# A change to a kernel

A Trainium2 kernel in raw Bass. Each change is traced through the code before it is run; then its result is given, and at the end why.

## The inputs

From the reference program:

~~~python
kernel_name = 'mk_sandwich_d1_jaxref_r8_60c4e7'
~~~

The reference program's inputs, by name, type and shape:

~~~text
L0_attn_x: float32 [2, 1024, 128]
L0_attn_Wq: float32 [128, 1024]
L0_attn_Wk: float32 [128, 1024]
L0_attn_Wv: float32 [128, 1024]
L0_attn_Wo: float32 [1024, 128]
L0_attn_bo: float32 [128]
L0_attn_rel_pos_bias: float32 [16, 128]
L0_ffn_Wfc_s: float32 [128, 512]
L0_ffn_bfc_s: float32 [512]
L0_ffn_Wproj_s: float32 [512, 128]
L0_ffn_bproj_s: float32 [128]
L0_ffn_Wr: float32 [128, 8]
L0_ffn_Wfc: float32 [8, 128, 512]
L0_ffn_bfc: float32 [8, 512]
L0_ffn_Wproj: float32 [8, 512, 128]
L0_ffn_bproj: float32 [8, 128]
~~~

## The kernel

This version passes the check below. Parts that the changes do not touch are left out, as marked.

~~~python
from contextlib import ExitStack
import concourse.bass as bass
from concourse import mybir
def transformer_block(
    nc: bass.Bass,
    x: bass.AP,
    Wq: bass.AP,
    Wk: bass.AP,
    Wv: bass.AP,
    Wo: bass.AP,
    bo: bass.AP,
    rel_pos_bias: bass.AP,
    Wfc_s: bass.AP,
    bfc_s: bass.AP,
    Wproj_s: bass.AP,
    bproj_s: bass.AP,
    Wr: bass.AP,
    Wfc: bass.AP,
    bfc: bass.AP,
    Wproj: bass.AP,
    bproj: bass.AP,
    out: bass.AP,
):
    f32 = mybir.dt.float32
    f32r = mybir.dt.float32r
    ALU = mybir.AluOpType
    ACT = mybir.ActivationFunctionType
    AX = mybir.AxisListType.X
    P = 128
    B, T, D = x.shape
    H, R = rel_pos_bias.shape
    HD = Wq.shape[1]
    DH = HD // H
    NB = B * T // P
    QB = T // P
    GELU_EARLY = 1
    HI_BY_ACT = 3
    S = B * QB
    CH = 4
    W = CH * P
    NC = QB // CH
    E = Wr.shape[1]
    NE = E + 1
    HID = Wfc_s.shape[1]
    HB = HID // P
    NCH = NB // CH
    EPS = 1e-5
    MASKED = 1e30
    SCALE = -1.0 / DH
    assert (P, D, R, DH, B, NC) == (128, 128, 128, 64, 2, 2)
    LAG_PE = 2
    LAG_ACT = 2
    LAG_DVE = 2
    GROUPS = [1 if i < CH else 2 for i in range(QB)]
    G_UNIT = sum(GROUPS)
    G_HEAD = B * G_UNIT
    def group_of(s, g):
        return (s // QB) * G_UNIT + sum(GROUPS[: s % QB]) + g
    PV_SLOT = {}
    WO_SLOT = {}
    PV0 = [7, 8, 9, 9]
    PV1 = [11, 11, 11, 11, 13, 13, 13, 13]
    WO = [11, 15]
    QK = [0, 1]
# ... lines 65 to 69 left out
    QK_SLOT = {QK[0]: (0, 1, 0), QK[1]: (0, 1, 1), QB + QK[0]: (1, 0, 0), QB + QK[1]: (1, 0, 1)}
    TAIL = max(WO_SLOT) + 1
    NORMS = ([(0, CH * c) for c in range(NCH)] + [(n, QB * b) for b in range(B) for n in (1, 2)]
             + [(3, CH * c) for c in range(NCH)])
    norms_to = lambda n, lo: NORMS.index((n, lo)) + 1
    SHARED_USE = sorted([(s, "qk", n, b, half) for s, (n, b, half) in QK_SLOT.items()]
                        + [(s % S, "wo", -(s // S), b, c) for s, (b, c) in WO_SLOT.items()])
    assert len({u[0] for u in SHARED_USE}) == len(SHARED_USE)
    N_TURN = H * 2 * P // W
    v_dram = nc.dram_tensor("v_scratch", (B * T, HD), f32, kind="Internal").ap()
    gate_dram = nc.dram_tensor("gate_scratch", (E, B * T), f32, kind="Internal").ap()
    bias_dram = nc.dram_tensor("bias_scratch", (H, 3 * P), f32, kind="Internal").ap()
    ctx = ExitStack()
    with ctx:
        def sb(name, shape, dt=f32):
            return ctx.enter_context(nc.sbuf_tensor(name, shape, dt))
        def pb(name, shape):
            return ctx.enter_context(nc.psum_tensor(name, shape, f32))
        def sem(name):
            return ctx.enter_context(nc.semaphore(name))
# ... lines 90 to 120 left out
        var_eps = sb("var_eps", [P, NB])
        std = sb("std", [P, NB])
        newton = sb("newton", [P, NB])
        rstd = sb("rstd", [P, NB])
        wv_hi = pT_hi[1][:, 0:2, :].rearrange("p a b -> p (a b)")
        wv_lo = pT_lo[1][:, 0:2, :].rearrange("p a b -> p (a b)")
# ... lines 127 to 158 left out
        def scores_at(i):
            return P if i == CH else 0
        def scores_of(i):
            return score_ps[:, i * W:(i + 1) * W] if i < CH else score_ps[:, (i % 2) * T + scores_at(i):(i % 2 + 1) * T]
        def scores_before(i):
            banks_of = lambda j: {j} if j < CH else {2 * (j % 2), 2 * (j % 2) + 1}
            return max(j for j in range(i - QB, i) if banks_of(j % QB) & banks_of(i)) + 1
# ... lines 166 to 194 left out
        v_evac_dve = sem("v_evac_dve")
        v_stored = [sem(f"v_stored{r}") for r in range(4)]
        zeros_ready = sem("zeros_ready")
        wqk_hi_done = sem("wqk_hi_done")
# ... lines 199 to 253 left out
        def _(sp):
# ... lines 255 to 265 left out
            def store_v(t):
                sp.wait_ge(v_evac_act, t + 1)
                sp.wait_ge(v_evac_dve, t + 1)
                sp.dma_start(v_dram[t * P:(t + 1) * P, :], probs[t % 4][:]).then_inc(v_stored[t % 4], 16)
            def load_v(h, b):
                src = bass.AP(v_dram.tensor, h * DH + b * T * HD, [[HD, P], [P * HD, QB], [1, DH]])
                sp.dma_start(v_raw[b][:], src).then_inc(v_loaded[b], 16)
            def place_qk(h, b):
                sp.wait_ge(qk_lo, h * (2 * B) + 2 * b + 2)
                for part in range(2):
                    sp.dma_start(q_hl[b][part * DH:(part + 1) * DH, :].bitcast(f32),
                                 k_hl[b][0:DH, part, :].bitcast(f32)).then_inc(q_copied[b], 16)
                sp.wait_ge(q_copied[b], h * 32 + 32)
                sp.dma_start(k_hl[b][0:DH, :, :].bitcast(f32), k_hl[b][DH:P, :, :].bitcast(f32))\
                  .then_inc(k_copied[b], 16)
            def head(h, last=False):
                if not (isinstance(h, int) and h == 0):
                    sp.wait_ge(v_ready, h * B)
                load_v(h, 1)
                place_qk(h, 1)
                if not last:
                    sp.wait_ge(v_ready, h * B + 1)
                    load_v(h + 1, 0)
                    place_qk(h + 1, 0)
# ... lines 290 to 292 left out
            for r in range(4):
                sp.wait_ge(v_stored[r], 16 * (NB // 4))
            load_v(0, 0)
            head(0)
# ... lines 297 to 299 left out
            def load_expert(i, wf, wp):
                sp.dma_start(wfc_raw[i][:], wf).then_inc(moe_w_loaded[i], 16)
                sp.dma_start(wproj_raw[i][:], wp).then_inc(moe_w_loaded[i], 16)
            load_expert(0, Wfc_s, Wproj_s.rearrange("(k p) n -> p k n", p=P))
            load_expert(1, Wfc[0, :, :], Wproj[0, :, :].rearrange("(k p) n -> p k n", p=P))
            def expert_src(e):
                return (bass.AP(Wfc.tensor, (e - 1) * (D * HID), [[HID, P], [1, HID]]),
                        bass.AP(Wproj.tensor, (e - 1) * (D * HID), [[D, P], [P * D, HB], [1, D]]))
            def reload(e, i):
                sp.wait_ge(wproj_ready, e - 1)
                load_expert(i, *expert_src(e))
            def load_gates(e, i):
                if not (isinstance(e, int) and e <= 2):
                    sp.wait_ge(gated_ready, (e - 1) * NCH)
                sp.dma_start(gate_rows[i], bass.AP(gate_dram.tensor, (e - 1) * (B * T), [[0, P], [1, B * T]]))\
                  .then_inc(gates_loaded[i], 16)
            reload(2, 0)
            sp.wait_ge(gate_T_ready, 1)
            for j in range(CH):
                sp.dma_start(bass.AP(gate_dram.tensor, j * P, [[B * T, E], [W, NCH], [1, P]]),
                             gate_T[j * E:(j + 1) * E, :, :]).then_inc(gates_stored, 16)
            sp.wait_ge(gates_stored, 16 * CH)
            load_gates(1, 1)
            load_gates(2, 0)
            with sp.Fori(3, NE - 1, 2) as e:
                for i in range(2):
                    reload(e + i, 1 - i)
                    load_gates(e + i, 1 - i)
            for c in range(NCH):
                sp.wait_ge(result_ready, c + 1)
                sp.dma_start(out_blocks[:, CH * c:CH * (c + 1), :],
                             normed[:, CH * c:CH * (c + 1), :]).then_inc(result_stored, 16)
            sp.wait_ge(result_stored, 16 * NCH)
        @block.gpsimd
        def _(pool):
            own = [0]
            def then_wait(ins):
                own[0] += 1
                ins.then_inc(pool_done, 1)
                pool.wait_ge(pool_done, own[0])
            then_wait(pool.memset(ident[:], 0.0))
            pool.affine_select(out=ident[:], in_=ident[:], compare_op=ALU.not_equal, fill=1.0, base=0,
                               pattern=[[-1, P]], channel_multiplier=1).then_inc(ident_ready, 1)
            then_wait(pool.memset(exchange[:], 0.0))
            pool.affine_select(out=exchange[:], in_=exchange[:], compare_op=ALU.not_equal, fill=1.0,
                               base=1 - P, pattern=[[1, P]], channel_multiplier=1).then_inc(ident_ready, 1)
            def split_wqk(h):
                pool.sem_inc(pool_passed, 1)
                pool.tensor_copy(wqk_hi, wqk[:, h, :]).then_inc(wqk_hi_done, 1)
                pool.wait_ge(wqk_hi_done, h + 1)
                pool.sem_inc(pool_passed, 1)
                pool.tensor_tensor(wqk_lo, wqk[:, h, :], wqk_hi, ALU.subtract).then_inc(wqk_ready, 1)
            def take_bias(h, b):
                pool.sem_inc(pool_passed, 1)
                pool.tensor_copy(bias_b[b][:], bias_all[:, h, :]).then_inc(bias_ready, 1)
            def zero_pads():
                for c in range(NC):
                    for part in (pT_hi, pT_lo):
                        zero = part[c][:, CH * c + CH - 1, (CH - 2) * P:(CH - 1) * P]
                        pool.tensor_scalar(zero, ident[:], 0.0, None, ALU.mult).then_inc(zeros_ready, 1)
            def split_v(h, b):
                n = h * B + b
                pool.wait_ge(v_loaded[b], h * 16 + 16)
                pool.sem_inc(pool_passed, 1)
                pool.tensor_copy(v_hl[b][:, :, 0:DH], v_raw[b][:]).then_inc(v_hi_done, 1)
                pool.wait_ge(v_hi_done, n + 1)
                pool.tensor_tensor(v_hl[b][:, :, DH:2 * DH], v_raw[b][:], v_hl[b][:, :, 0:DH],
                                   ALU.subtract).then_inc(v_ready, 1)
            def add_head(h, b, c):
                n = h * (B * NC) + b * NC + c
                pool.wait_ge(wo_scaled, n + 1)
                if not (isinstance(n, int) and n == 0):
                    pool.wait_ge(acc_added, n)
                blocks = slice(QB * b + CH * c, QB * b + CH * (c + 1))
                pool.tensor_tensor(acc[:, blocks, :], acc[:, blocks, :],
                                   head_out[c][:].rearrange("p (t d) -> p t d", d=D), ALU.add)\
                    .then_inc(acc_added, 1)
            def slot(h, s, carried, last):
                if carried and s + S in WO_SLOT:
                    add_head(h - 1, *WO_SLOT[s + S])
                if s in WO_SLOT:
                    add_head(h, *WO_SLOT[s])
                if s == 1:
                    if carried:
                        pool.wait_ge(min_ready, h * S)
                    take_bias(h, 1)
                if s == 5:
                    pool.wait_ge(qk_psum, h * (2 * B) + 2 * B)
                    if not last:
                        split_wqk(h + 1)
                    if carried:
                        pool.wait_ge(oT_psum, h * (B * NC))
                    split_v(h, 1)
                if s == QB and not last:
                    pool.wait_ge(min_ready, h * S + QB)
                    take_bias(h + 1, 0)
                if s == QB + 5 and not last:
                    pool.wait_ge(oT_psum, h * (B * NC) + NC)
                    split_v(h + 1, 0)
            pool.wait_ge(wqk_loaded, 32)
            pool.wait_ge(wqk_scaled, 1)
            split_wqk(0)
            pool.wait_ge(wv_hi_done, 1)
            pool.tensor_tensor(wv_lo, wv[:], wv_hi, ALU.subtract).then_inc(wv_split, 1)
            zero_pads()
            pool.dma_start(acc[:], bass.AP(bo.tensor, 0, [[0, P], [0, NB], [1, D]])).then_inc(acc_started, 16)
            pool.dma_start(wr[:], Wr).then_inc(small_loaded, 16)
            for first_row, biases in ((0, bfc_s.rearrange("(k p) -> k p", p=P)),
                                      (HB, bfc.rearrange("e (k p) -> (e k) p", p=P)),
                                      (NE * HB, bproj_s.rearrange("(a n) -> a n", a=1)),
                                      (NE * HB + 1, bproj)):
                pool.dma_start(layer_bias[first_row:first_row + biases.shape[0], :], biases)\
                    .then_inc(small_loaded, 16)
            pool.wait_ge(bias_turned, N_TURN)
            take_bias(0, 0)
            pool.wait_ge(acc_started, 16)
            split_v(0, 0)
            for s in range(S):
                slot(0, s, False, False)
            with pool.Fori(1, H - 1) as h:
                for s in range(S):
                    slot(h, s, True, False)
            for s in range(S):
                slot(H - 1, s, True, True)
            def split_wfc(e, i):
                pool.wait_ge(moe_w_loaded[i], (e - i) * 16 + 32)
                if not (isinstance(e, int) and e < 2):
                    pool.wait_ge(fc_psum, (e - 1) * (NCH * HB))
                pool.sem_inc(pool_passed, 1)
                pool.tensor_copy(wfc_hi[i], wfc_raw[i][:]).then_inc(wfc_hi_done, 1)
                pool.wait_ge(wfc_hi_done, e + 1)
                pool.tensor_tensor(wfc_lo[i], wfc_raw[i][:], wfc_hi[i], ALU.subtract).then_inc(wfc_ready, 1)
            def split_wproj(e, i):
                if not (isinstance(e, int) and e < 2):
                    pool.wait_ge(moe_psum, (e - 1) * NCH)
                pool.sem_inc(pool_passed, 1)
                pool.tensor_copy(wproj_hi[i], wproj_raw[i][:]).then_inc(wproj_hi_done, 1)
                pool.wait_ge(wproj_hi_done, e + 1)
                pool.tensor_tensor(wproj_lo[i], wproj_raw[i][:], wproj_hi[i], ALU.subtract).then_inc(wproj_ready, 1)
            def add_expert(e, c):
                pool.wait_ge(gated_ready, e * NCH + c + 1)
                if not (isinstance(e, int) and e == 1):
                    pool.wait_ge(moe_added, (e - 2) * NCH + c + 1)
                cols = slice(c * W, (c + 1) * W)
                pool.sem_inc(pool_passed, 1)
                pool.tensor_tensor(acc_T[:, cols], acc_T[:, cols], gated[c % 2][:], ALU.add).then_inc(moe_added, 1)
            def expert(e, i):
                split_wfc(e + 1, i)
                add_expert(e, 0)
                split_wproj(e + 1, i)
                for c in range(1, NCH):
                    add_expert(e, c)
            pool.wait_ge(small_loaded, 16 * 5)
            then_wait(pool.tensor_copy(wr_hi, wr[:]))
            pool.tensor_tensor(wr_lo, wr[:], wr_hi, ALU.subtract).then_inc(wr_ready, 1)
            for s in range(S, TAIL):
                if s in WO_SLOT:
                    if WO_SLOT[s] == (B - 1, NC - 1):
                        pool.wait_ge(oT_psum, H * B * NC - 1)
                        split_wfc(0, 0)
                    add_head(H - 1, *WO_SLOT[s])
            split_wproj(0, 0)
            split_wfc(1, 1)
            split_wproj(1, 1)
            expert(1, 0)
            with pool.Fori(2, NE - 2, 2) as e:
                expert(e, 1)
                expert(e + 1, 0)
            for c in range(NCH):
                add_expert(NE - 1, c)
        @block.scalar
        def _(act):
            act.dma_start(rel[:], rel_pos_bias).then_inc(rel_loaded, 16)
            act.dma_start(wqk[:, :, 0:DH], Wq.rearrange("p (h d) -> p h d", h=H)).then_inc(wqk_loaded, 16)
            act.dma_start(wqk[:, :, DH:2 * DH], Wk.rearrange("p (h d) -> p h d", h=H)).then_inc(wqk_loaded, 16)
            act.dma_start(wv[:], Wv).then_inc(wv_loaded, 16)
            def root(n, lo, hi):
                act.wait_ge(var_ready, norms_to(n, lo))
                act.activation(std[:, lo:hi], var_eps[:, lo:hi], ACT.Sqrt).then_inc(std_ready, 1)
            def nT_evac(n, c):
                act.wait_ge(nT_psum, n * NCH + c + 1)
                act.activation(nT_hi[:, c * W:(c + 1) * W], trans_ps[c % 2][:], ACT.Copy)\
                   .then_inc(nT_hi_ready, 1)
            def split_qk_hi(h, b, half):
                act.wait_ge(qk_psum, h * (2 * B) + 2 * b + half + 1)
                if not (isinstance(h, int) and h == 0):
                    act.wait_ge(scores_ready, h * S + QB * b + QB - S)
                act.activation(k_hl[b][:, 0, half * W:(half + 1) * W], shared_ps[:], ACT.Copy).then_inc(qk_hi, 1)
            root(0, CH * 0, CH * 1)
            root(0, CH * 1, CH * 2)
            act.wait_ge(wqk_loaded, 32)
            act.activation(wqk[:, :, 0:DH], wqk[:, :, 0:DH], ACT.Copy, scale=SCALE).then_inc(wqk_scaled, 1)
            root(0, CH * 2, CH * 3)
            root(0, CH * 3, CH * 4)
            act.wait_ge(wv_loaded, 16)
            act.activation(wv_hi, wv[:], ACT.Copy).then_inc(wv_hi_done, 1)
            nT_evac(0, 0)
            nT_evac(0, 1)
            split_qk_hi(0, 0, 0)
            nT_evac(0, 2)
            split_qk_hi(0, 0, 1)
            nT_evac(0, 3)
            bias_flat = bias_all[:].rearrange("p h c -> p (h c)")
            for t in range(NB):
                act.wait_ge(v_psum, 2 * t + 1)
                if t >= 4:
                    act.wait_ge(v_stored[t % 4], 16 * (t // 4))
                act.activation(probs[t % 4][:, 0:W], banks[(2 * t) % 4], ACT.Copy).then_inc(v_evac_act, 1)
                n = t - (NB - N_TURN)
                if n >= 0:
                    act.wait_ge(bias_turn_psum, n + 1)
                    act.activation(bias_flat[:, n * W:(n + 1) * W], trans_ps[n % 2][:], ACT.Copy)\
                       .then_inc(bias_turned, 1)
            for r in range(4):
                act.wait_ge(v_stored[r], 16 * (NB // 4))
            def exp(h, s):
                n = P * (s % QB + 1)
                act.wait_ge(min_ready, h * S + s + 1)
                act.activation(probs[s % 4][:, 0:n], scores_of(s % QB)[:, 0:n], ACT.Exp,
                               bias=row_min[:, s:s + 1], scale=-1.0,
                               accum_out=row_sum[:, s:s + 1]).then_inc(probs_ready, 1)
            def split_hi(h, s):
                b, i = divmod(s, QB)
                c, q = divmod(i, CH)
                u = h * (B * NC) + b * NC + c
                if q == 0 and not (isinstance(u, int) and u < NC):
                    act.wait_ge(oT_psum, u - (NC - 1))
                for g in range(GROUPS[i]):
                    k = group_of(s, g)
                    m = min(CH, i + 1 - CH * g)
                    act.wait_ge(pT_psum, h * G_HEAD + k + 1)
                    act.activation(pT_hi[c][:, CH * g:CH * g + m, q * P:(q + 1) * P],
                                   trans_ps[k % 2][:, 0:m * P].rearrange("p (m q) -> p m q", q=P),
                                   ACT.Copy).then_inc(pT_hi_ready, 1)
            def copy_oT(h, b, c, j0, j1):
                if j1 < CH * (c + 1):
                    return
                act.wait_ge(oT_psum, h * (B * NC) + b * NC + c + 1)
                act.activation(oT[c][:], out_ps[:], ACT.Copy).then_inc(oT_ready, 1)
            def slot(h, s, carried, last):
                if s >= LAG_ACT:
                    split_hi(h, s - LAG_ACT)
                elif carried:
                    split_hi(h - 1, s - LAG_ACT + S)
                exp(h, s)
                if s in PV_SLOT:
                    copy_oT(h, *PV_SLOT[s])
                if carried and s + S in PV_SLOT:
                    copy_oT(h - 1, *PV_SLOT[s + S])
                if s in QK_SLOT:
                    nxt, b, half = QK_SLOT[s]
                    if not (nxt and last):
                        split_qk_hi(h + nxt, b, half)
            for s in range(S):
                slot(0, s, False, False)
            with act.Fori(1, H - 1) as h:
                for s in range(S):
                    slot(h, s, True, False)
            for s in range(S):
                slot(H - 1, s, True, True)
            def normalise_moe_in(b):
                act.wait_ge(offset_ready, b + 1)
                for t in range(QB * b, QB * (b + 1)):
                    act.activation(normed[:, t, :], x_sb[:, t, :], ACT.Identity, bias=offset[:, t:t + 1],
                                   scale=rstd[:, t:t + 1]).then_inc(moe_in_ready, 1)
            for s in range(S, TAIL):
                if s - LAG_ACT < S:
                    split_hi(H - 1, s - LAG_ACT)
                if s in PV_SLOT:
                    if s == max(PV_SLOT):
                        root(1, 0, QB)
                    copy_oT(H - 1, *PV_SLOT[s])
            root(2, 0, QB)
            normalise_moe_in(0)
            for c in range(NC):
                nT_evac(1, c)
            root(1, QB, NB)
            def hidden_units(e, c):
                def high(k):
                    act.wait_ge(hidden_ready, e * (NCH * HB) + c * HB + k + 1)
                    if k == 0 and not (isinstance(e, int) and e == 0 and c < 2):
                        act.wait_ge(moe_psum, e * NCH + c - 1)
                    act.sem_inc(act_passed, 1)
                    act.activation(hidden_hi[c % 2][k], hidden[c % 2][k], ACT.Copy).then_inc(hidden_hi_act, 1)
                for k in range(HB):
                    act.wait_ge(fc_psum, e * (NCH * HB) + c * HB + k + 1)
                    if not (isinstance(e, int) and e == 0 and c < 2):
                        act.wait_ge(hidden_lo_ready, e * (NCH * HB) + (c - 2) * HB + k + 1)
                    act.sem_inc(act_passed, 1)
                    act.activation(hidden[c % 2][k], banks[k], ACT.Gelu_apprx_tanh,
                                   bias=layer_bias_T[:, bass.ds(e * HB + k, 1)]).then_inc(hidden_ready, 1)
                    if 0 < k <= HI_BY_ACT:
                        high(k - 1)
            act.wait_ge(layer_bias_psum, 1)
            act.activation(layer_bias_T[:], shared_ps[:, 0:NE * HB + NE], ACT.Copy).then_inc(layer_bias_ready, 1)
            act.wait_ge(layer_bias_ready, 1)
            if GELU_EARLY:
                hidden_units(0, 0)
            root(2, QB, NB)
            normalise_moe_in(1)
            if not GELU_EARLY:
                hidden_units(0, 0)
            hidden_units(0, 1)
            for c in range(NC, NCH):
                nT_evac(1, c)
            act.wait_ge(logit_ready, 1)
            act.activation(rank[:], logit[:], ACT.Exp).then_inc(exp_ready, 1)
            hidden_units(0, 2)
            hidden_units(0, 3)
            with act.Fori(1, NE) as e:
                for c in range(NCH):
                    hidden_units(e, c)
            for c in range(NCH):
                root(3, CH * c, CH * (c + 1))
        @block.vector
        def _(dve):
            own = [0]
            def then_wait(ins):
                own[0] += 1
                ins.then_inc(dve_done, 1)
                dve.wait_ge(dve_done, own[0])
            dve.memset(bias_line[:, 0:P], 0.0)
            then_wait(dve.memset(bias_line[:, 2 * P:3 * P], MASKED))
            dve.wait_ge(rel_loaded, 16)
            then_wait(dve.tensor_scalar(bias_line[:, P:2 * P], rel[:], rel[:, 0:1], SCALE,
                                        ALU.subtract, ALU.mult))
            def moments(src, lo, hi, first=0):
                for t in range(lo, hi):
                    last = dve.bn_stats(stats[:, t, :], src[:, t - first, :])
                then_wait(last)
                for t in range(lo, hi):
                    last = dve.bn_aggr(mv[:, t, :], stats[:, t, :])
                then_wait(last)
                dve.tensor_scalar(var_eps[:, lo:hi], mv[:, lo:hi, 1], EPS, None, ALU.add).then_inc(var_ready, 1)
            def inverse_std(n, lo, hi):
                r, v, t = rstd[:, lo:hi], var_eps[:, lo:hi], newton[:, lo:hi]
                dve.wait_ge(std_ready, norms_to(n, lo))
                then_wait(dve.reciprocal(r, std[:, lo:hi]))
                then_wait(dve.tensor_tensor(t, r, r, ALU.mult))
                then_wait(dve.scalar_tensor_tensor(out=t, in0=t, scalar=-0.5, in1=v, op0=ALU.mult, op1=ALU.mult))
                then_wait(dve.scalar_tensor_tensor(out=r, in0=t, scalar=1.5, in1=r, op0=ALU.add, op1=ALU.mult))
            def normalise(dst, src, lo, hi, first=0):
                for t in range(lo, hi):
                    last = dve.tensor_scalar(dst[:, t, :], src[:, t - first, :], mv[:, t, 0:1], rstd[:, t:t + 1],
                                             ALU.subtract, ALU.mult)
                return last
            def nT_evac(n, c):
                dve.wait_ge(nT_hi_ready, n * NCH + c + 1)
                dve.tensor_tensor(nT_lo[:, c * W:(c + 1) * W], trans_ps[c % 2][:],
                                  nT_hi[:, c * W:(c + 1) * W], ALU.subtract).then_inc(nT_ready, 1)
            def split_qk_lo(h, b, half):
                cols = slice(half * W, (half + 1) * W)
                dve.wait_ge(qk_hi, h * (2 * B) + 2 * b + half + 1)
                dve.tensor_tensor(k_hl[b][:, 1, cols], shared_ps[:], k_hl[b][:, 0, cols],
                                  ALU.subtract).then_inc(qk_lo, 1)
            for c in range(NCH):
                dve.wait_ge(x_loaded[c], 16)
                moments(x_sb, CH * c, CH * (c + 1))
            for c in range(NCH):
                inverse_std(0, CH * c, CH * (c + 1))
                normalise(normed, x_sb, CH * c, CH * (c + 1)).then_inc(normed_ready, 1)
                if c:
                    nT_evac(0, c - 1)
                if c >= 2:
                    split_qk_lo(0, 0, c - 2)
            nT_evac(0, NCH - 1)
            for t in range(NB):
                dve.wait_ge(v_psum, 2 * t + 2)
                if t >= 4:
                    dve.wait_ge(v_stored[t % 4], 16 * (t // 4))
                dve.tensor_copy(probs[t % 4][:, W:2 * W], banks[(2 * t + 1) % 4]).then_inc(v_evac_dve, 1)
            def row_minimum(h, s):
                b, i = divmod(s, QB)
                ps = scores_of(i)
                n, near = P * (i + 1), min(2 * P, P * (i + 1))
                dve.wait_ge(scores_ready, h * S + s + 1)
                if i == 0:
                    dve.wait_ge(bias_ready, h * B + b + 1)
                start = 3e38
                if i >= 2:
                    dve.tensor_reduce(far_min[:, s:s + 1], ps[:, 0:n - near], AX, ALU.min)\
                       .then_inc(far_ready, 1)
                    dve.wait_ge(far_ready, h * (B * (QB - 2)) + b * (QB - 2) + i - 1)
                    start = far_min[:, s:s + 1]
                dve.sem_inc(dve_passed, 1)
                dve.tensor_tensor_reduce(out=ps[:, n - near:n], in0=ps[:, n - near:n],
                                         in1=bias_b[b][:, 2 * P - near:2 * P], scale=1.0, scalar=start,
                                         op0=ALU.add, op1=ALU.min,
                                         accum_out=row_min[:, s:s + 1]).then_inc(min_ready, 1)
            def split_lo(h, s):
                b, i = divmod(s, QB)
                c, q = divmod(i, CH)
                for g in range(GROUPS[i]):
                    k = group_of(s, g)
                    m = min(CH, i + 1 - CH * g)
                    dst = (slice(None), slice(CH * g, CH * g + m), slice(q * P, (q + 1) * P))
                    dve.wait_ge(pT_hi_ready, h * G_HEAD + k + 1)
                    dve.tensor_tensor(pT_lo[c][dst], trans_ps[k % 2][:, 0:m * P].rearrange("p (m q) -> p m q", q=P),
                                      pT_hi[c][dst], ALU.subtract).then_inc(pT_ready, 1)
            def invert_sums(h, b, c, j0, j1):
                if j0 > 0:
                    return
                s = QB * b + CH * c
                dve.wait_ge(probs_ready, h * S + s + CH)
                dve.reciprocal(row_inv[:, s:s + CH], row_sum[:, s:s + CH]).then_inc(inv_ready, 1)
            def scale_head(h, b, c):
                n = h * (B * NC) + b * NC + c
                dve.wait_ge(wo_psum, n + 1)
                dve.wait_ge(inv_ready, n + 1)
                if not (isinstance(n, int) and n < NC):
                    dve.wait_ge(acc_added, n - (NC - 1))
                blocks = slice(QB * b + CH * c, QB * b + CH * (c + 1))
                dve.tensor_tensor(head_out[c][:].rearrange("p (t d) -> p t d", d=D),
                                  shared_ps[:].rearrange("p (t d) -> p t d", d=D),
                                  row_inv[:, blocks].unsqueeze(2).broadcast_to([P, CH, D]),
                                  ALU.mult).then_inc(wo_scaled, 1)
            def slot(h, s, carried, last):
                row_minimum(h, s)
                if s >= LAG_DVE:
                    split_lo(h, s - LAG_DVE)
                elif carried:
                    split_lo(h - 1, s - LAG_DVE + S)
                for slots, do in ((PV_SLOT, invert_sums), (WO_SLOT, scale_head)):
                    if s in slots:
                        do(h, *slots[s])
                    if carried and s + S in slots:
                        do(h - 1, *slots[s + S])
                if s in QK_SLOT:
                    nxt, b, half = QK_SLOT[s]
                    if not (nxt and last):
                        split_qk_lo(h + nxt, b, half)
            for s in range(S):
                slot(0, s, False, False)
            with dve.Fori(1, H - 1) as h:
                for s in range(S):
                    slot(h, s, True, False)
            for s in range(S):
                slot(H - 1, s, True, True)
            def add_normed(b):
                lo, hi = QB * b, QB * (b + 1)
                inverse_std(1, lo, hi)
                dve.tensor_tensor(shift[:, lo:hi], mv[:, lo:hi, 0], rstd[:, lo:hi], ALU.mult)
                for t in range(lo, hi):
                    last = dve.scalar_tensor_tensor(out=x_sb[:, t, :], in0=acc[:, t, :],
                                                    scalar=rstd[:, t:t + 1], in1=x_sb[:, t, :],
                                                    op0=ALU.mult, op1=ALU.add)
                then_wait(last)
                moments(x_sb, lo, hi)
            def moe_in_scale(b):
                lo, hi = QB * b, QB * (b + 1)
                inverse_std(2, lo, hi)
                dve.scalar_tensor_tensor(out=offset[:, lo:hi], in0=mv[:, lo:hi, 0], scalar=-1.0,
                                         in1=rstd[:, lo:hi], op0=ALU.mult, op1=ALU.mult).then_inc(offset_ready, 1)
            for s in range(S, TAIL):
                if s - LAG_DVE < S:
                    split_lo(H - 1, s - LAG_DVE)
                if s in PV_SLOT:
                    invert_sums(H - 1, *PV_SLOT[s])
                if s == S + LAG_DVE - 1:
                    dve.wait_ge(acc_added, (H - 1) * B * NC + NC)
                    moments(acc, 0, QB)
                if s in WO_SLOT:
                    if s == max(WO_SLOT):
                        add_normed(0)
                    scale_head(H - 1, *WO_SLOT[s])
            moe_in_scale(0)
            dve.wait_ge(acc_added, H * B * NC)
            moments(acc, QB, NB)
            for c in range(NC):
                nT_evac(1, c)
            add_normed(1)
            moe_in_scale(1)
            def split_hidden(e, c):
                for k in range(HB):
                    raw, hi, lo = (a[c % 2][k] for a in (hidden, hidden_hi, hidden_lo))
                    if k == 0 and not (isinstance(e, int) and e == 0 and c < 2):
                        dve.wait_ge(moe_psum, e * NCH + c - 1)
                    if k < HI_BY_ACT:
                        dve.wait_ge(hidden_hi_act, (e * NCH + c) * HI_BY_ACT + k + 1)
                    else:
                        dve.wait_ge(hidden_ready, e * (NCH * HB) + c * HB + k + 1)
                        dve.sem_inc(dve_passed, 1)
                        dve.tensor_copy(hi, raw).then_inc(hidden_hi_dve, 1)
                        dve.wait_ge(hidden_hi_dve, (e * NCH + c) * (HB - HI_BY_ACT) + k - HI_BY_ACT + 1)
                    dve.sem_inc(dve_passed, 1)
                    dve.tensor_tensor(lo, raw, hi, ALU.subtract).then_inc(hidden_lo_ready, 1)
            def gate_expert(e, c, i):
                cols = slice(c * W, (c + 1) * W)
                bias = layer_bias_T[:, bass.ds(NE * HB + e, 1)]
                dve.wait_ge(moe_psum, e * NCH + c + 1)
                if isinstance(e, int) and e == 0:
                    dve.tensor_scalar(acc_T[:, cols], trans_ps[c % 2][:], bias, None, ALU.add)\
                       .then_inc(gated_ready, 1)
                    return
                if c == 0:
                    dve.wait_ge(gates_loaded[i], (e + i) * 8)
                if not (isinstance(e, int) and e == 1 and c < 2):
                    dve.wait_ge(moe_added, (e - 1) * NCH + c - 1)
                dve.sem_inc(dve_passed, 1)
                dve.scalar_tensor_tensor(out=gated[c % 2][:], in0=trans_ps[c % 2][:], scalar=bias,
                                         in1=gate_rows[i][:, cols], op0=ALU.add, op1=ALU.mult)\
                   .then_inc(gated_ready, 1)
            dve.wait_ge(layer_bias_ready, 1)
            split_hidden(0, 0)
            for c in range(NC, NCH):
                nT_evac(1, c)
            split_hidden(0, 1)
            for k in range(E):
                last = dve.memset(order[:, k:k + 1], float(E - k))
            then_wait(last)
            dve.wait_ge(logit_psum, 1)
            parts = out_ps[:, 0:2 * NB * E].rearrange("p (t h e) -> p t h e", h=2, e=E)
            each = lambda a: a.unsqueeze(2).broadcast_to([P, NB, E])
            then_wait(dve.tensor_copy(logit[:], parts[:, :, 1, :]))
            then_wait(dve.tensor_tensor(logit[:], parts[:, :, 0, :], logit[:], ALU.add))
            then_wait(dve.tensor_reduce(top[0][:], logit[:], AX, ALU.max))
            dve.tensor_tensor(logit[:], logit[:], each(top[0][:]), ALU.subtract).then_inc(logit_ready, 1)
            dve.wait_ge(exp_ready, 1)
            prefer = order[:].unsqueeze(1).broadcast_to([P, NB, E])
            for i in range(2):
                then_wait(dve.tensor_reduce(top[i][:], rank[:], AX, ALU.max))
                then_wait(dve.tensor_tensor(pick[i][:], rank[:], each(top[i][:]), ALU.is_equal))
                then_wait(dve.tensor_tensor(pick[i][:], pick[i][:], prefer, ALU.mult))
                then_wait(dve.tensor_reduce(first[:], pick[i][:], AX, ALU.max))
                then_wait(dve.tensor_tensor(pick[i][:], pick[i][:], each(first[:]), ALU.is_equal))
                if i == 0:
                    then_wait(dve.scalar_tensor_tensor(
                        out=rank[:].rearrange("p t e -> p (t e)"), in0=pick[0][:].rearrange("p t e -> p (t e)"),
                        scalar=-2.0, in1=rank[:].rearrange("p t e -> p (t e)"), op0=ALU.mult, op1=ALU.add))
            then_wait(dve.tensor_tensor(first[:], top[0][:], top[1][:], ALU.add))
            then_wait(dve.reciprocal(first[:], first[:]))
            for i in range(2):
                then_wait(dve.tensor_tensor(top[i][:], top[i][:], first[:], ALU.mult))
                then_wait(dve.tensor_tensor(pick[i][:], pick[i][:], each(top[i][:]), ALU.mult))
            dve.tensor_tensor(gate[:], pick[0][:], pick[1][:], ALU.add).then_inc(gate_ready, 1)
            gate_expert(0, 0, 0)
            split_hidden(0, 2)
            gate_expert(0, 1, 0)
            dve.wait_ge(gate_T_psum, 1)
            dve.tensor_copy(gate_T, out_ps[0:CH * E, :].rearrange("p (c q) -> p c q", q=P))\
               .then_inc(gate_T_ready, 1)
            split_hidden(0, 3)
            gate_expert(0, 2, 0)
            for t in range(NB):
                dve.tensor_scalar(x_sb[:, t, :], x_sb[:, t, :], shift[:, t:t + 1], None, ALU.subtract)
            def expert(e, i, before):
                for c in range(NCH):
                    split_hidden(e, c)
                    if c:
                        gate_expert(e, c - 1, i)
                    else:
                        gate_expert(before, NCH - 1, 1 - i)
# ... lines 852 to 855 left out
            def out_moments(c):
                moe_out = (shared_ps, out_ps)[c % 2][:].rearrange("p (t d) -> p t d", d=D)
                blocks = slice(CH * c, CH * (c + 1))
                dve.wait_ge(moe_out_psum, c + 1)
                then_wait(dve.tensor_copy(normed[:, blocks, :], moe_out))
                moments(normed, CH * c, CH * (c + 1))
            def add_out(c):
                lo, hi = CH * c, CH * (c + 1)
                inverse_std(3, lo, hi)
                then_wait(normalise(normed, normed, lo, hi))
                dve.tensor_tensor(normed[:, lo:hi, :], normed[:, lo:hi, :], x_sb[:, lo:hi, :], ALU.add)\
                   .then_inc(result_ready, 1)
# ... lines 868 to 882 left out
        def _(pe):
            def three(dst, w_hi, w_lo, m_hi, m_lo, start=True, stop=True):
                pe.matmul(dst, w_hi, m_hi, start=start, stop=False)
                pe.matmul(dst, w_hi, m_lo, start=False, stop=False)
                return pe.matmul(dst, w_lo, m_hi, start=False, stop=stop)
            def transposes(n, c):
                if n:
                    pe.wait_ge(moe_in_ready, CH * (c + 1))
                else:
                    pe.wait_ge(normed_ready, c + 1)
                if n or c >= 2:
                    pe.wait_ge(nT_ready, n * NCH + c - 1)
                for j in range(CH):
                    last = pe.transpose(trans_ps[c % 2][:, j * P:(j + 1) * P], normed[:, CH * c + j, :], ident[:])
                last.then_inc(nT_psum, 1)
            def project_qk(h, b, half):
                pe.wait_ge(wqk_ready, h + 1)
                cols = slice(b * T + half * W, b * T + (half + 1) * W)
                three(shared_ps[:], wqk_hi, wqk_lo, nT_hi[:, cols], nT_lo[:, cols]).then_inc(qk_psum, 1)
            pe.wait_ge(ident_ready, 1)
# ... lines 903 to 911 left out
            for t in range(NB):
                if t % CH == 0:
                    pe.wait_ge(nT_ready, t // CH + 1)
                for half in range(2):
                    if t >= 2:
                        pe.wait_ge(v_evac_act if half == 0 else v_evac_dve, t - 1)
                    cols, rows = slice(half * W, (half + 1) * W), slice(t * P, (t + 1) * P)
                    three(banks[(2 * t + half) % 4], nT_hi[:, rows], nT_lo[:, rows],
                          wv_hi[:, cols], wv_lo[:, cols]).then_inc(v_psum, 1)
                n = t - (NB - N_TURN)
# ... lines 922 to 930 left out
            def wait_shared(h, s, last):
                uses = [u for u in SHARED_USE if u[0] < s and not (isinstance(h, int) and h == 0 and u[2] < 0)
                        and not (last and u[2] > 0)]
                if isinstance(h, int) and h == 0 and not uses:
                    pe.wait_ge(qk_lo, NC)
                    return
                _, kind, n, b, part = uses[-1] if uses else SHARED_USE[-1]
                n = h + n if uses else h - 1
                if kind == "qk":
                    pe.wait_ge(qk_lo, n * (2 * B) + 2 * b + part + 1)
                else:
                    pe.wait_ge(wo_scaled, n * (B * NC) + b * NC + part + 1)
            def scores(h, s):
                b, i = divmod(s, QB)
                if i == 0:
                    pe.wait_ge(k_copied[b], h * 16 + 16)
                if not (isinstance(h, int) and h == 0 and s < CH):
                    pe.wait_ge(probs_ready, h * S + s - i + scores_before(i))
                q = q_hl[b][:, i * P:(i + 1) * P]
# ... lines 950 to 957 left out
            def transpose_probs(h, s, g):
                i = s % QB
                k = group_of(s, g)
                if g == 0:
                    pe.wait_ge(probs_ready, h * S + s + 1)
                if not (isinstance(h, int) and h == 0 and k < 2):
                    pe.wait_ge(pT_ready, h * G_HEAD + k - 1)
                for j in range(CH * g, min(CH * (g + 1), i + 1)):
                    o = (j - CH * g) * P
                    last = pe.transpose(trans_ps[k % 2][:, o:o + P], probs[s % 4][:, j * P:(j + 1) * P], ident[:])
                last.then_inc(pT_psum, 1)
            def values(h, b, c, j0, j1):
                u = h * (B * NC) + b * NC + c
                nk = CH * (c + 1)
                if j0 == 0:
                    pe.wait_ge(pT_ready, h * G_HEAD + group_of(QB * b + CH * c + CH - 1, c) + 1)
                    if c == 0:
                        pe.wait_ge(v_ready, h * B + b + 1)
                    if isinstance(u, int) and u == 0:
                        pe.wait_ge(zeros_ready, 2 * NC)
                    else:
# ... lines 979 to 986 left out
            def project_out(h, b, c, j0, j1):
                if j0 == 0:
                    pe.wait_ge(oT_ready, h * (B * NC) + b * NC + c + 1)
                for j in range(j0, j1):
                    last = pe.matmul(shared_ps[:, j * P:(j + 1) * P], oT[c][:, j * P:(j + 1) * P],
                                     wo[:, h, :], start=True, stop=True)
                if j1 == CH:
                    last.then_inc(wo_psum, 1)
            def fillers(h, s, last):
                first = isinstance(h, int) and h == 0
                pieces = []
                for n, at in ((h - 1, s + S), (h, s)):
# ... lines 999 to 1007 left out
                if s in QK_SLOT:
                    nxt, b, half = QK_SLOT[s]
                    if not (nxt and last):
                        pieces.append(lambda: (wait_shared(h, s, last), project_qk(h + nxt, b, half)))
                return pieces
            def slot(h, s, carried, last):
                scores(h, s)
                pieces = fillers(h, s, last)
                n, t = (h, s - LAG_PE) if s >= LAG_PE else (h - 1, s - LAG_PE + S)
                if s >= LAG_PE or carried:
                    for g in range(GROUPS[t % QB]):
                        transpose_probs(n, t, g)
                        if pieces:
                            pieces.pop(0)()
                for piece in pieces:
                    piece()
# ... lines 1024 to 1043 left out
            def logits():
                pe.wait_ge(wr_ready, 1)
                pe.wait_ge(nT_ready, 2 * NCH)
                for t in range(NB):
                    for part in (nT_hi, nT_lo):
                        last = pe.matmul(out_ps[:, 2 * E * t:2 * E * t + 4 * DH], part[:, t * P:(t + 1) * P],
                                         wqk_hl[:], start=part is nT_hi, stop=part is nT_lo)
                last.then_inc(logit_psum, 1)
            def hidden_units(e, c, i):
                for k in range(HB):
                    if not (isinstance(e, int) and e == 0 and c == 0):
                        pe.wait_ge(hidden_ready, e * (NCH * HB) + (c - 1) * HB + k + 1)
                    ws, ts = slice(k * P, (k + 1) * P), slice(c * W, (c + 1) * W)
                    three(banks[k], wfc_hi[i][:, ws], wfc_lo[i][:, ws], nT_hi[:, ts], nT_lo[:, ts])\
                        .then_inc(fc_psum, 1)
            def second_layer(e, c, i):
                pe.wait_ge(hidden_lo_ready, e * (NCH * HB) + c * HB + HB)
                if c == 0:
                    pe.wait_ge(wproj_ready, e + 1)
                if not (isinstance(e, int) and e == 0 and c < 2):
                    pe.wait_ge(gated_ready, e * NCH + c - 1)
                for k in range(HB):
                    last = three(trans_ps[c % 2][:], wproj_hi[i][:, k, :], wproj_lo[i][:, k, :],
                                 hidden_hi[c % 2][k], hidden_lo[c % 2][k], start=k == 0, stop=k == HB - 1)
                last.then_inc(moe_psum, 1)
            def expert(e, i, before):
                pe.wait_ge(wfc_ready, e + 1)
                for c in range(NCH):
                    hidden_units(e, c, i)
                    if c:
                        second_layer(e, c - 1, i)
                    else:
                        second_layer(before, NCH - 1, 1 - i)
            def transpose_gates():
                pe.wait_ge(gate_ready, 1)
                for c in range(NCH):
                    last = pe.transpose(out_ps[0:CH * E, c * P:(c + 1) * P],
                                        gate[:, CH * c:CH * (c + 1), :].rearrange("p j e -> p (j e)"), ident[:])
                last.then_inc(gate_T_psum, 1)
# ... lines 1083 to 1105 left out
            def transpose_out(c):
                pe.wait_ge(moe_added, (NE - 2) * NCH + c + 1)
                if c >= 2:
                    pe.wait_ge(var_ready, norms_to(3, CH * (c - 2)))
                for j in range(CH):
                    t = CH * c + j
                    last = pe.transpose((shared_ps, out_ps)[c % 2][:, j * P:(j + 1) * P],
                                        acc_T[:, t * P:(t + 1) * P], ident[:])
                last.then_inc(moe_out_psum, 1)
# ... lines 1115 to 1127 left out
_INS = ["L0_attn_x", "L0_attn_Wq", "L0_attn_Wk", "L0_attn_Wv", "L0_attn_Wo", "L0_attn_bo",
        "L0_attn_rel_pos_bias", "L0_ffn_Wfc_s", "L0_ffn_bfc_s", "L0_ffn_Wproj_s", "L0_ffn_bproj_s",
        "L0_ffn_Wr", "L0_ffn_Wfc", "L0_ffn_bfc", "L0_ffn_Wproj", "L0_ffn_bproj"]
def kernel(**inputs):
# ... lines 1132 to 1137 left out
    for name in _INS:
        a = _np.ascontiguousarray(inputs[name])
        arrays[f"in_{name}"] = a
        args.append(nc.dram_tensor(f"in_{name}", a.shape, _mybir.dt.from_np(a.dtype), kind="ExternalInput").ap())
    shape = inputs["L0_attn_x"].shape
    args.append(nc.dram_tensor("out_0", shape, _mybir.dt.float32, kind="ExternalOutput").ap())
# ... lines 1144 to 1147 left out
~~~

## The check

Each version is built for the chip and then run in the instruction-level simulator with its race detector on. The run must end, and the outputs must be finite and agree with the reference within bounds. A version can fail by a data race, a semaphore race, a deadlock, NaN or inf, wrong values, a read of memory that it has not written, or a refusal by the build. The simulator fills memory that was never written with NaN and refuses most reads of bytes that still belong to an earlier tile.

## Change 1, to the kernel above

~~~diff
--- before.py
+++ after.py
@@ -485,20 +485,21 @@
                 if not (isinstance(h, int) and h == 0):
                     act.wait_ge(scores_ready, h * S + QB * b + QB - S)
                 act.activation(k_hl[b][:, 0, half * W:(half + 1) * W], shared_ps[:], ACT.Copy).then_inc(qk_hi, 1)
-            root(0, CH * 0, CH * 1)
-            root(0, CH * 1, CH * 2)
+            root(0, 0, CH)
+            root(0, CH, 2 * CH)
+            nT_evac(0, 0)
             act.wait_ge(wqk_loaded, 32)
             act.activation(wqk[:, :, 0:DH], wqk[:, :, 0:DH], ACT.Copy, scale=SCALE).then_inc(wqk_scaled, 1)
-            root(0, CH * 2, CH * 3)
-            root(0, CH * 3, CH * 4)
+            root(0, 2 * CH, 3 * CH)
+            nT_evac(0, 1)
             act.wait_ge(wv_loaded, 16)
             act.activation(wv_hi, wv[:], ACT.Copy).then_inc(wv_hi_done, 1)
-            nT_evac(0, 0)
-            nT_evac(0, 1)
+            root(0, 3 * CH, 4 * CH)
             split_qk_hi(0, 0, 0)
             nT_evac(0, 2)
             split_qk_hi(0, 0, 1)
             nT_evac(0, 3)
+            act.activation(std[:], rstd[:], ACT.Exp)
             bias_flat = bias_all[:].rearrange("p h c -> p (h c)")
             for t in range(NB):
                 act.wait_ge(v_psum, 2 * t + 1)
@@ -510,10 +511,10 @@
                     act.wait_ge(bias_turn_psum, n + 1)
                     act.activation(bias_flat[:, n * W:(n + 1) * W], trans_ps[n % 2][:], ACT.Copy)\
                        .then_inc(bias_turned, 1)
-            for r in range(4):
-                act.wait_ge(v_stored[r], 16 * (NB // 4))
             def exp(h, s):
                 n = P * (s % QB + 1)
+                if isinstance(h, int) and h == 0 and s < 4:
+                    act.wait_ge(v_stored[s], 16 * (NB // 4))
                 act.wait_ge(min_ready, h * S + s + 1)
                 act.activation(probs[s % 4][:, 0:n], scores_of(s % QB)[:, 0:n], ACT.Exp,
                                bias=row_min[:, s:s + 1], scale=-1.0,
@@ -655,13 +656,12 @@
             for c in range(NCH):
                 dve.wait_ge(x_loaded[c], 16)
                 moments(x_sb, CH * c, CH * (c + 1))
-            for c in range(NCH):
                 inverse_std(0, CH * c, CH * (c + 1))
                 normalise(normed, x_sb, CH * c, CH * (c + 1)).then_inc(normed_ready, 1)
                 if c:
                     nT_evac(0, c - 1)
-                if c >= 2:
-                    split_qk_lo(0, 0, c - 2)
+            for half in range(2):
+                split_qk_lo(0, 0, half)
             nT_evac(0, NCH - 1)
             for t in range(NB):
                 dve.wait_ge(v_psum, 2 * t + 2)
~~~

### Trace

1. The diff, hunk by hunk.
 - ACT prologue: `root(0, ..)` calls respelled with the same bounds (CH = 4: 0-4, 4-8, 8-12, 12-16). `nT_evac(0, 0)` moves before the `wqk` scaling, `nT_evac(0, 1)` before `wv_hi`, and the last root after `wv_hi`. Touches `std`, `nT_hi`, `trans_ps[0/1]`, `std_ready`, `nT_hi_ready`.
 - ACT: new `act.activation(std[:], rstd[:], ACT.Exp)` with no increment. Touches `std`, `rstd`, 16 columns each.
 - ACT: the four waits `v_stored[r] >= 64` after the V loop go away, and `exp(0, s)` for s < 4 waits on `v_stored[s]`. Touches `probs`.
 - DVE prologue: the two chunk loops become one, and both `split_qk_lo(0, 0, half)` calls follow it. Touches `stats`, `mv`, `var_eps`, `rstd`, `newton`, `normed`, `nT_lo`, `k_hl[0]`, `shared_ps`, `qk_lo`.

2. Root numbering. NORMS begins with (0,0), (0,4), (0,8), (0,12), so `norms_to` gives 1, 2, 3, 4. Roots still run in that order on ACT and moments in that order on DVE, so `var_ready` and `std_ready` count as before. 2 * CH = 8 and 3 * CH = 12 are the entries looked up, so `.index` succeeds.

3. Does ACT and DVE order now form a cycle?
 - DVE c=0: moments gives `var_ready` 1. ACT root 1 gives `std_ready` 1. DVE inverts and gives `normed_ready` 1. At c=0 there is no evacuation.
 - ACT root 2 needs `var_ready` 2, from DVE c=1 moments, which follow only `std_ready` 1. Then `std_ready` 2 and `normed_ready` 2.
 - DVE `nT_evac(0, 0)` waits `nT_hi_ready` 1. ACT `nT_evac(0, 0)` is next after root 2 and waits `nT_psum` 1, from PE `transposes(0, 0)`, which needs `normed_ready` 1. It closes.
 - DVE c=2: `var_ready` 3. ACT has meanwhile scaled `wqk` (a DMA wait only) and meets root 3, giving `std_ready` 3 and `normed_ready` 3. DVE `nT_evac(0, 1)` needs `nT_hi_ready` 2; ACT's own copy sits after root 3 and needs `nT_psum` 2, hence `normed_ready` 2. Met.
 - DVE c=3: `var_ready` 4. ACT passes `wv_hi` and root 4, then `normed_ready` 4.

4. The last trip: DVE `nT_evac(0, 2)` waits `nT_hi_ready` 3, and ACT reaches that only after `split_qk_hi(0, 0, 0)`, which waits `qk_psum` 1. PE `project_qk(0, 0, 0)` waits `wqk_ready` 1. Pool gives that from `split_wqk(0)` after `wqk_scaled`, earlier on ACT. Chunk 0 of `nT` is ready from `nT_ready` 1. No dependence on DVE work after `nT_evac(0, 2)` is printed.

5. Can the delayed `split_qk_lo(0, 0, 0)` block PE before `transposes(0, 2)`? That transpose waits `normed_ready` 3 and `nT_ready` 0 + 2 - 1 = 1, both met before c=3. The PE order of transposes against the two projections lies in the unprinted lines 903 to 911. If the second projection preceded transpose 2 and waited on `qk_lo` 1, DVE would wait for a transpose queued behind it. ACT's order, both before and after, is half 0, chunk 2, half 1, chunk 3; it points to chunk 2 ahead of half 1. With that order, DVE finishes chunk 2, then low half 0 raises `qk_lo` to 1, PE projects half 1, ACT copies it, DVE subtracts, and chunk 3 follows. `transposes(0, 3)` needs `nT_ready` 2 and `normed_ready` 4, available either side. This stays open only in the unseen order.

6. Is `shared_ps` still protected between halves? Half 1 overwrites what the later `split_qk_lo` reads. Before, `nT_ready` 3 came after `qk_lo` 1 on DVE; now it comes before. A PE wait on `nT_ready` 3 in place of `qk_lo` would expose a race. Half 1 covers tokens 512-1023, chunk 1, whose data only needs `nT_ready` 2, a value that never implied the subtraction of half 0 even before. Thus a wait on `qk_lo` is the natural guard, as `wait_shared` uses elsewhere. That line is unprinted. Later, `wait_shared` with h=0 and no uses waits `qk_lo` NC = 2, unaffected.

7. `trans_ps` banks. Transpose 2 reuses `trans_ps[0]` after `nT_ready` 1, and transpose 3 reuses `trans_ps[1]` after 2. DVE subtracts only after ACT's `nT_hi_ready` for the same chunk, so ACT and DVE do not read one bank together. ACT's earlier chunk 0 read has DVE waiting for it.

8. Merged DVE loop data. `stats`, `mv`, `var_eps`, `newton` and `rstd` use per-chunk columns. `inverse_std` ends each dependent step with `then_wait`; `normalise` reads `rstd` after that and `mv` after the wait in `moments`. `var_eps` is read by DVE after `std_ready`, which follows ACT's wait on `var_ready`. Each `dve_done` wait matches a single increment source in program order. Nothing is read before its producer.

9. The new Exp: who wrote `rstd[:]`, 16 columns? It follows ACT `nT_evac(0, 3)`, which waited `nT_psum` 4. PE transpose 3 waited `normed_ready` 4, and DVE gave that after all four `inverse_std` calls had finished. So all columns are written and ordered. The same chain orders DVE's `reciprocal(r, std)` reads before the overwrite of `std`. Input is near 1 for ordinary data, so the result is finite. `rank` uses Exp without a bias operand already, so the operand form is legal; both are SBUF fp32.

10. Does the Exp lack an increment that someone needs? `std` is next written by `root(1, 0, QB)` on ACT and read by DVE after that root's `std_ready` 5. `rstd` is next written by DVE `inverse_std(1, ..)`, after `std_ready` 5 too. The Trainium skill states ScalarE as strict FIFO, and that root is many waits later on ACT, so its completion follows the Exp. Nobody reads the Exp's values: columns 0-7 and 8-15 are each rewritten by roots before their next `reciprocal`.

11. Moved `v_stored` waits. Each `probs[r]` is stored for t = r, r+4, r+8, r+12, four DMAs, 64 in total. `exp(0, 0)` writes `probs[0]` after `v_stored[0]` 64, and so on to s = 3. s = 4 writes `probs[0]`, already waited for at s = 0. Its columns reach past W, into DVE's evacuated half, but SP's store waited on `v_evac_dve`, so 64 also covers those writes. `exp` in the loop, h >= 1, comes later still.

12. What else stood behind the removed waits? Between them and `exp(0, 3)` ACT does `split_qk_hi` for b=1 in slots 0 and 1, `split_hi(0, 0)` and `split_hi(0, 1)` in slots 2 and 3. They write `k_hl[1]` and `pT_hi[0]`, while the pending stores read `probs`. `wv_hi` aliases `pT_hi[1]`, reached only from i = 4, and `split_hi` waits `pT_psum` behind all V matmuls on PE. `transpose_probs` reads `probs` only after `probs_ready`, hence after the new wait. SP keeps its own four waits before `load_v(0, 0)`, so DRAM is safe.

13. Could the new wait hang? SP issues each store on `v_evac_act` and `v_evac_dve`, both given in the V loops that precede the slots. Value 64 is the final one of each semaphore and each has one DMA outstanding at a time: evacuation t waits for store t-4. No ambiguous wait arises.

14. Weighing. The printed counts, lifetimes and orders close. The riskiest new access is the unsignalled Exp over `std` and `rstd`, closed on entry by `act.wait_ge(nT_psum, ..)` at 4 and, for DVE's next accesses, on exit by `dve.wait_ge(std_ready, norms_to(n, lo))`. The remaining doubt is the unseen PE prologue order against the delayed `split_qk_lo`; a hang would be first there, a race on `shared_ps` second. The version is forecast to pass.

Verdict before the run: it passes the check (chance of passing: 84 in 100).

### Result

The version passed the check.

## Why change 1 passed

A near version deadlocked:

~~~text
DeadlockException: Deadlock detected!
simulate(): machine quiescent with 28 timeline(s) still parked — deadlock:
  core 0 I-1571: parked on SemWait { wait: SyncWait { sync_type: semaphore, id: 146, ant_name: Some("qk_hi"), wait_mode: sem_ge_imm, wait_value: Some(1), wait_reg: None }, receive_overhead_ns: 7 }
  core 0 I-288: parked on SemWait { wait: SyncWait { sync_type: semaphore, id: 115, ant_name: Some("bias_turned"), wait_mode: sem_ge_imm, wait_value: Some(8), wait_reg: None }, receive_overhead_ns: 8 }
[cut]
~~~

From that version to this one:

~~~diff
--- before.py
+++ after.py
@@ -661,6 +661,6 @@
                 if c:
                     nT_evac(0, c - 1)
-                if c >= 2:
-                    split_qk_lo(0, 0, c - 2)
+            for half in range(2):
+                split_qk_lo(0, 0, half)
             nT_evac(0, NCH - 1)
             for t in range(NB):
~~~

The riskiest place is the merged DVE chunk loop against the new ACT order. ACT runs `split_qk_hi(0, 0, 0)`, the only source of `qk_hi` 1, after `root(0, 3 * CH, 4 * CH)`. That root waits for `var_ready` 4, given by `moments(x_sb, CH * c, CH * (c + 1))` at c = 3.

In the near version, `if c >= 2: split_qk_lo(0, 0, c - 2)` stood inside the merged loop. At c = 2 DVE waited for `qk_hi` 1 before producing `var_ready` 4, while ACT waited for `var_ready` 4 before producing `qk_hi` 1. The message shows a wait parked on `qk_hi` at 1, which fits `split_qk_lo(0, 0, 0)`. The wait on `bias_turned` at 8 is likely Pool's, stalled downstream. The cut message does not show ACT's wait.

Here `for half in range(2): split_qk_lo(0, 0, half)` follows the loop, so all four `moments` calls come first. The kernel before the change was protected by a separate moments loop: all four `var_ready` increments preceded any `split_qk_lo`, and ACT's roots all stood before the split too.

The rule comes from the code, and the message agrees: on queues run in order, a wait must not precede the producer that its own release depends on.

On a chip. No chip run of this version is shown, and a pass in the simulator leaves that open.

The trace in hindsight. Steps 3 and 4 decided it. They walk `var_ready` 1 to 4, put root 4 after the c = 3 moments, and show DVE meeting `nT_hi_ready` 3 only once all four moments are out. The trace never says outright that a `split_qk_lo` inside the loop would close a cycle through root 4. Step 5 asks only about PE order, and step 14 ranks the Exp as riskiest, so the main hazard is covered but not named. Steps 5 and 6 rested on the left-out PE prologue, inferring its order from ACT's; the pass settles both doubts for the simulator, with no hang and no race on `shared_ps` reported. The near run does not test the Exp or the moved `v_stored` waits separately.

To carry over. When two producer loops are merged on one engine and another engine's prologue is reordered, check each wait inside the merged loop: does its increment sit behind a wait for a later trip of that same loop?
